# A change to a kernel

A Trainium2 kernel in Tile for eight cores. Each change is traced through the code before it is run; then its result is given, and at the end why.

## The inputs

From the reference program:

~~~python
kernel_name = 'mk_perceiver_d1_seqx_r4_c0166e'
~~~

The reference program's inputs, by name, type and shape, before any split over the cores:

~~~text
x: bfloat16 [8, 64, 256]
ctx_768: bfloat16 [8, 1601, 192]
L0_xattn_Wq: bfloat16 [256, 1024]
L0_xattn_Wk: bfloat16 [192, 1024]
L0_xattn_Wv: bfloat16 [192, 1024]
L0_xattn_Wo: bfloat16 [1024, 256]
L0_xattn_bo: bfloat16 [256]
L0_attn_norm_w: bfloat16 [256]
L0_attn_x_proj_w: bfloat16 [144, 256]
L0_attn_dt_proj_w: bfloat16 [256, 16]
L0_attn_dt_proj_b: bfloat16 [256]
L0_attn_A_log: bfloat16 [256, 64]
L0_attn_D: bfloat16 [256]
L0_attn_out_proj_w: bfloat16 [256, 256]
L0_ffn_weight: bfloat16 [256, 256]
L0_ffn_bias: bfloat16 [256]
~~~

## The kernel

This version passes the check below.

~~~python
import math
from concourse import mybir
BF = mybir.dt.bfloat16
F = mybir.dt.float32
I32 = mybir.dt.int32
ACT = mybir.ActivationFunctionType
OP = mybir.AluOpType
AX = mybir.AxisListType
KT = 13
LAST = 1601 - 12 * 128
NQ = 32
PW = 416
C0 = 16
def input_shard_spec():
    b = ("core_a", "core_b", "hbm")
    return {"x": (b, None, None), "ctx_768": (b, None, None)}
def kernel(tc, ins, outs):
    nc = tc.nc
    V, S, G, T = nc.vector, nc.scalar, nc.gpsimd, nc.tensor
    out = outs[0]
    sb_cm = tc.sbuf_pool(name="sb", bufs=1)
    sb = sb_cm.__enter__()
    ps_cm = tc.psum_pool(name="ps", bufs=1)
    ps = ps_cm.__enter__()
    tiles = {}
    def tl(shape, dt, name):
        if name not in tiles:
            tiles[name] = sb.tile(shape, dt, name=name)
        return tiles[name]
    def pt(shape, dt, name, tag="gen", bufs=3):
        return ps.tile(shape, dt, name=name, tag=tag, bufs=bufs)
    S.preload_act_table_set("natural_log_exp_and_others")
    x_in = tl([64, 256], BF, "x_in")
    ctx = tl([128, 6, PW], BF, "ctx")
    ctxl = tl([LAST, 200], BF, "ctxl")
    wq = tl([128, 2, 1024], BF, "wq")
    wk = tl([96, 2, 1024], BF, "wk")
    wv = tl([96, 2, 1024], BF, "wv")
    wo = tl([128, 8, 256], BF, "wo")
    bo = tl([1, 256], BF, "bo")
    nw = tl([128, 2], BF, "nw")
    xpd = tl([16, 256], BF, "xpd")
    xbc = tl([128, 256], BF, "xbc")
    dtw = tl([128, 2, 16], BF, "dtw")
    dtb = tl([1, 256], BF, "dtb")
    alog = tl([128, 2, 64], BF, "alog")
    dD = tl([128, 2], BF, "dD")
    opw = tl([128, 2, 256], BF, "opw")
    fw = tl([128, 2, 256], BF, "fw")
    fb = tl([1, 256], BF, "fb")
    idf = tl([128, 128], F, "idf")
    V.memset(idf[:], 0.0)
    G.affine_select(out=idf[:], in_=idf[:], compare_op=OP.not_equal, fill=1.0, base=0,
                    pattern=[[-1, 128]], channel_multiplier=1)
    idb = tl([128, 128], BF, "idb")
    G.tensor_copy(idb[:], idf[:])
    zeros = tl([128, 512], BF, "zeros")
    V.memset(zeros[:], 0.0)
    eps = tl([128, 3], F, "eps")
    V.memset(eps[:, 2:3], -math.log(7.5))
    V.memset(eps[:, 0:1], 1e-5)
    V.memset(eps[:, 1:2], 1e-11)
    V.memset(ctx[:, :, C0 - 1:C0], 1.0)
    V.memset(ctx[:, :, C0 + 384:C0 + 385], 1.0)
    V.memset(ctxl[:, 0:1], 1.0)
    ones1 = tl([1, 64], BF, "ones1")
    V.memset(ones1[:], 1.0)
    idd = tl([64, 2, 64], F, "idd")
    G.tensor_copy(idd[:], idf[0:64, 0:64].unsqueeze(1).to_broadcast([64, 2, 64]))
    onec = tl([128, 1], F, "onec")
    V.memset(onec[:], 1.0)
    def row(nm):
        return ins[nm][:].rearrange("(o d) -> o d", o=1)
    cx = ins["ctx_768"]
    main = cx[0, 0:1536, :].rearrange("(p t) c -> p (t c)", p=128)
    D = nc.sync.dma_start
    D(out=x_in[:], in_=ins["x"][0, :, :])
    D(out=wk[:], in_=ins["L0_xattn_Wk"][:, :].rearrange("(k p) f -> p k f", p=96))
    D(out=wq[:], in_=ins["L0_xattn_Wq"][:, :].rearrange("(k p) f -> p k f", p=128))
    for i in range(2):
        D(out=ctx[:, 3 * i:3 * i + 3, C0:C0 + 384],
          in_=main[:, 1152 * i:1152 * i + 1152].rearrange("p (t c) -> p t c", c=384))
    D(out=ctxl[:, 1:193], in_=cx[0, 1536:1601, :])
    D(out=xpd[:], in_=ins["L0_attn_x_proj_w"][0:16, :])
    D(out=xbc[:], in_=ins["L0_attn_x_proj_w"][16:144, :])
    D(out=dtw[:], in_=ins["L0_attn_dt_proj_w"][:, :].rearrange("(k p) r -> p k r", p=128))
    D(out=opw[:], in_=ins["L0_attn_out_proj_w"][:, :].rearrange("(k p) d -> p k d", p=128))
    with nc.allow_non_contiguous_dma(reason="small vectors"):
        D(out=nw[:], in_=ins["L0_attn_norm_w"][:].rearrange("(k p) -> p k", p=128))
        D(out=dD[:], in_=ins["L0_attn_D"][:].rearrange("(k p) -> p k", p=128))
    D(out=wv[:], in_=ins["L0_xattn_Wv"][:, :].rearrange("(k p) f -> p k f", p=96))
    D(out=wo[:], in_=ins["L0_xattn_Wo"][:, :].rearrange("(k p) d -> p k d", p=128))
    D(out=bo[:], in_=row("L0_xattn_bo"))
    D(out=dtb[:], in_=row("L0_attn_dt_proj_b"))
    D(out=alog[:], in_=ins["L0_attn_A_log"][:, :].rearrange("(k p) n -> p k n", p=128))
    D(out=fw[:], in_=ins["L0_ffn_weight"][:, :].rearrange("(k p) d -> p k d", p=128))
    D(out=fb[:], in_=row("L0_ffn_bias"))
    def ctx_rows(kt, n, aug):
        if kt == 12:
            return ctxl[0:n, 0:193] if aug else ctxl[0:n, 1:193]
        o = C0 + 192 * (kt % 2)
        if not aug:
            return ctx[0:n, kt // 2, o:o + 192]
        return ctx[0:n, kt // 2, o - 1:o + 192] if kt % 2 == 0 else ctx[0:n, kt // 2, o:o + 193]
    def rows_of(kt):
        return 128 if kt < 12 else LAST
    order = tc.manual_schedule(engines={mybir.EngineType.PE})
    order.__enter__()
    st1 = tl([64, 6], F, "st1")
    V.bn_stats(st1[:], x_in[:])
    mv1 = tl([64, 2], F, "mv1")
    V.bn_aggr(mv1[:], st1[:])
    rs1 = tl([64, 1], F, "rs1")
    S.activation(rs1[:], mv1[:, 1:2], ACT.Ln, bias=eps[0:64, 0:1])
    S.activation(rs1[:], rs1[:], ACT.Exp, scale=-0.5)
    xn1 = tl([64, 256], BF, "xn1")
    V.tensor_scalar(xn1[:], x_in[:], mv1[:, 0:1], rs1[:], op0=OP.subtract, op1=OP.mult)
    warm = pt([128, 512], F, "warm")
    for _ in range(6):
        T.matmul(warm[:], lhsT=zeros[:, 0:128], rhs=zeros[:], start=True, stop=True)
    px = pt([128, 2, 64], BF, "px")
    for k in range(2):
        T.transpose(px[:, k, :], xn1[:, k * 128:(k + 1) * 128], idb[0:64, 0:64])
    xn1T = tl([128, 2, 64], BF, "xn1T")
    V.tensor_copy(xn1T[:], px[:])
    wkT = tl([128, 8, 192], BF, "wkT")
    for g in range(2):
        pw = pt([128, 4, 192], BF, "pw")
        for i in range(4):
            hp = 4 * g + i
            for k in range(2):
                T.transpose(pw[:, i, k * 96:(k + 1) * 96], wk[:, k, hp * 128:(hp + 1) * 128], idb[0:96, 0:96])
        (S.copy if g else V.tensor_copy)(wkT[:, 4 * g:4 * g + 4, :], pw[:])
    pq = pt([128, 8, 64], F, "pq")
    for hp in range(8):
        for k in range(2):
            T.matmul(pq[:, hp, :], lhsT=wq[:, k, hp * 128:(hp + 1) * 128], rhs=xn1T[:, k, :],
                     start=(hp == 0 and k == 0), stop=(k == 1), skip_group_check=True)
    qT = tl([128, 8, 64], BF, "qT")
    S.copy(qT[:, 0:4], pq[:, 0:4])
    S.copy(qT[:, 4:8], pq[:, 4:8])
    ctxT = tl([96, 2, KT * 128], BF, "ctxT")
    def ctx_transpose(k0, k1):
        pc = pt([96, 2, 4, 128], BF, "pc")
        for kt in range(k0, k1):
            n = rows_of(kt)
            for k in range(2):
                T.transpose(pc[:, k, kt - k0, 0:n], ctx_rows(kt, n, False)[:, k * 96:(k + 1) * 96], idb[0:n, 0:n])
        for k in range(2):
            for lo, hi, w in ((k0, min(k1, 12), 128), (max(k0, 12), k1, LAST)):
                if lo < hi:
                    src = pc[:, k, lo - k0:hi - k0, 0:w]
                    dst = ctxT[:, k, lo * 128:lo * 128 + (hi - lo) * w].rearrange("p (a b) -> p a b", b=w)
                    V.tensor_copy(dst, src)
    ctx_transpose(0, 4)
    qt = [tl([96, 2, 2, 8, NQ], BF, "qt%d" % i) for i in range(2)]
    for k in range(2):
        for h2 in range(2):
            pqt = pt([96, 8, 64], F, "pqt")
            r = slice(h2 * 64, h2 * 64 + 64)
            for hp in range(8):
                T.matmul(pqt[:, hp, :], lhsT=wkT[r, hp, k * 96:(k + 1) * 96], rhs=qT[r, hp, :],
                         start=(hp == 0), stop=True, skip_group_check=True)
            for i in range(2):
                (V.tensor_copy if h2 else S.copy)(qt[i][:, k, h2], pqt[:, :, i * NQ:(i + 1) * NQ])
    ctx_transpose(4, 6)
    def prep_scan_weights():
        nwf = tl([128, 2], F, "nwf")
        G.tensor_copy(nwf[:], nw[:])
        xbcT = tl([128, 2, 128], BF, "xbcT")
        pp = pt([128, 2, 128], BF, "pp")
        for k in range(2):
            T.transpose(pp[:, k, :], xbc[:, k * 128:(k + 1) * 128], idb[:])
        for k in range(2):
            V.tensor_scalar(xbcT[:, k, :], pp[:, k, :], nwf[:, k:k + 1], None, op0=OP.mult)
        yield
        dtwT = tl([16, 256], BF, "dtwT")
        pd = pt([16, 2, 128], BF, "pd")
        for k in range(2):
            T.transpose(pd[:, k, :], dtw[:, k, :], idb[:])
        V.tensor_copy(dtwT[:], pd[:].rearrange("p k d -> p (k d)"))
        yield
        wdl = tl([128, 2, 256], BF, "wdl")
        pl = pt([128, 2, 256], F, "pl")
        for k in range(2):
            T.matmul(pl[:, k, :], lhsT=xpd[:, k * 128:(k + 1) * 128], rhs=dtwT[:], start=True, stop=True,
                     skip_group_check=True)
        for k in range(2):
            V.tensor_scalar(wdl[:, k, :], pl[:, k, :], nwf[:, k:k + 1], None, op0=OP.mult)
        yield
        opwT = tl([128, 2, 256], BF, "opwT")
        po = pt([128, 2, 256], BF, "po")
        for k in range(2):
            for o in range(2):
                T.transpose(po[:, k, o * 128:(o + 1) * 128], opw[:, o, k * 128:(k + 1) * 128], idb[:])
        dDf = tl([128, 2], F, "dDf")
        G.tensor_copy(dDf[:], dD[:])
        for k in range(2):
            V.tensor_scalar(opwT[:, k, :], po[:, k, :], dDf[:, k:k + 1], None, op0=OP.mult)
        opwp = tl([128, 2, 2, 128], BF, "opwp")
        for o in range(2):
            for h in range(2):
                for f in range(2):
                    src = opw[:, o, f * 128:f * 128 + 128].rearrange("p (r h w j) -> p h w r j", r=4, h=2, w=2)[:, h]
                    G.tensor_copy(opwp[:, o, h, f * 64:f * 64 + 64].rearrange("p (w r j) -> p w r j", w=2, r=4), src)
        yield
        opwS = tl([128, 2, 256], BF, "opwS")
        pn = pt([128, 2, 256], BF, "pn")
        for k in range(2):
            for o in range(2):
                T.transpose(pn[:, k, o * 128:(o + 1) * 128], opwp[:, o, k, :], idb[:])
        V.tensor_copy(opwS[:], pn[:])
        expA = tl([128, 2, 64], BF, "expA")
        S.activation(expA[:], alog[:], ACT.Exp)
        m16 = tl([128, 16], BF, "m16")
        m8 = tl([128, 8], BF, "m8")
        mrh = tl([128, 8], BF, "mrh")
        mg = tl([128, 8], F, "mg")
        with nc.allow_low_precision(reason="zeros and ones"):
            V.tensor_reduce(m16[:], idf[:].rearrange("p (g j) -> p j g", g=8), axis=AX.X, op=OP.add)
            V.tensor_reduce(m8[:], idf[:].rearrange("p (g j) -> p j g", g=16), axis=AX.X, op=OP.add)
            V.tensor_reduce(mrh[:], idf[:].rearrange("p (g j) -> p g j", g=8), axis=AX.X, op=OP.add)
        V.tensor_reduce(mg[:], idf[:].rearrange("p (h g j) -> p g h j", h=2, g=8), axis=AX.XY, op=OP.add)
        mk1 = tl([128, 16, 34], BF, "mk1")
        mk2 = tl([128, 8, 32], BF, "mk2")
        G.tensor_copy(mk1[:], m16[:].unsqueeze(2).to_broadcast([128, 16, 34]))
        G.tensor_copy(mk2[:], m8[:].unsqueeze(2).to_broadcast([128, 8, 32]))
        expAm = tl([128, 2, 8, 64], BF, "expAm")
        for f in range(2):
            G.tensor_tensor(expAm[:, f], expA[:, f].unsqueeze(1).to_broadcast([128, 8, 64]),
                            mrh[:].unsqueeze(2).to_broadcast([128, 8, 64]), op=OP.mult)
        for i in range(2):
            G.memset(tl([128, 4, 128], BF, "lb%d" % i)[:], 0.0)
            G.memset(tl([128, 4, 153], BF, "cbd%d" % i)[:], 0.0)
            G.memset(tl([128, 128], BF, "u%d" % i)[:], 0.0)
            G.memset(tl([128, 2, 34], BF, "dtr%d" % i)[:], 1e36)
    def quantize(src, p, nb, dst, tag):
        am = tl([p, nb], F, "am" + tag)
        V.tensor_reduce(am[:], src, axis=AX.X, op=OP.max, apply_absolute_value=True)
        sc = tl([p, nb], F, "sc" + tag)
        V.tensor_scalar(sc[:], am[:], 1.0 / 7.5, 1e-30, op0=OP.mult, op1=OP.max)
        rc = tl([p, nb], F, "rc" + tag)
        V.reciprocal(rc[:], sc[:])
        v = tl([p, nb, 32], F, "v" + tag)
        V.tensor_tensor(v[:], src, rc[:].unsqueeze(2).to_broadcast([p, nb, 32]), op=OP.mult)
        to_grid(v, p, nb, sc, dst, tag)
    def to_grid(v, p, nb, sc, dst, tag):
        m = tl([p, nb, 32], F, "m" + tag)
        V.tensor_scalar(m[:].bitcast(I32), v[:].bitcast(I32), 0x7F800000, None, op0=OP.bitwise_and)
        V.tensor_scalar(m[:], m[:], 1.0, 1.5 * 2.0 ** 20, op0=OP.max, op1=OP.mult)
        V.scalar_tensor_tensor(v[:], v[:], -(2.0 ** -20), m[:], op0=OP.add, op1=OP.add)
        V.tensor_tensor(v[:], v[:], m[:], op=OP.subtract)
        V.tensor_tensor(dst, v[:], sc[:].unsqueeze(2).to_broadcast([p, nb, 32]), op=OP.mult)
    def prep_ffn_weights():
        wd = tl([128, 2, 256], BF, "wd")
        quantize(fw[:].rearrange("p k (b e) -> p (k b) e", e=32), 128, 16,
                 wd[:].rearrange("p k (b e) -> p (k b) e", e=32), "w")
        yield
        wdT = tl([128, 2, 256], BF, "wdT")
        po = pt([128, 2, 256], BF, "po")
        for k in range(2):
            for o in range(2):
                T.transpose(po[:, k, o * 128:(o + 1) * 128], wd[:, o, k * 128:(k + 1) * 128], idb[:])
        V.tensor_copy(wdT[:], po[:])
    den = tl([128, 8], F, "den")
    def new_u():
        return [pt([128, 2, 256], F, "U", tag="u", bufs=2) for _ in range(2)]
    def ucol(kt):
        return slice(1, 194) if kt % 2 else slice(0, 193)
    def attend(i, work=None, first=0):
        U = new_u()
        p, work = {}, work or iter(())
        def scores(kt):
            n = rows_of(kt)
            if i == 0 and kt in (3, 5):
                ctx_transpose(*((6, 10) if kt == 3 else (10, 13)))
            s = pt([128, 512], F, "s", tag="s", bufs=3)
            for k in range(2):
                T.matmul(s[0:n, :], lhsT=ctxT[:, k, kt * 128:kt * 128 + n],
                         rhs=qt[i][:, k].rearrange("p a b q -> p (a b q)"), start=(k == 0), stop=(k == 1))
            p[kt] = sb.tile([128, 512], BF, name="p", bufs=4)
            S.activation(p[kt][0:n, :], s[0:n, :], ACT.Exp, scale=0.125)
        for kt in range(-2, KT):
            if kt + 2 < KT:
                scores(kt + 2)
            if kt < 0:
                continue
            if kt >= first:
                next(work, None)
            n = rows_of(kt)
            for j in range(4):
                T.matmul(U[j // 2][:, j % 2, ucol(kt)], lhsT=p[kt][0:n, j * 128:(j + 1) * 128],
                         rhs=ctx_rows(kt, n, True), start=(kt == 0 and j % 2 == 0), stop=(kt == KT - 1),
                         skip_group_check=True)
        for _ in work:
            pass
        return U
    def attend_max(i):
        U = new_u()
        for j in range(4):
            qcols = qt[i][:].rearrange("p k a b q -> p k (a b q)")
            mx = tl([128, 4], F, "rowmax")
            sp = []
            for b in range(4):
                w = min(512, 1601 - 512 * b)
                s = pt([128, 512], F, "smax", tag="gen" if b < 3 else "s", bufs=3)
                for k in range(2):
                    T.matmul(s[:, 0:w], lhsT=qcols[:, k, j * 128:(j + 1) * 128],
                             rhs=ctxT[:, k, 512 * b:512 * b + w], start=(k == 0), stop=(k == 1))
                V.tensor_reduce(mx[:, b:b + 1], s[:, 0:w], axis=AX.X, op=OP.max)
                sp.append(s)
            nm = tl([128, 1], F, "nm")
            V.tensor_reduce(nm[:], mx[:], axis=AX.X, op=OP.max)
            V.tensor_scalar(nm[:], nm[:], -0.125, None, op0=OP.mult)
            pr = tl([128, 1601], BF, "pr")
            for b in range(4):
                w = min(512, 1601 - 512 * b)
                S.activation(pr[:, 512 * b:512 * b + w], sp[b][:, 0:w], ACT.Exp, bias=nm[:], scale=0.125)
            for kt in range(KT):
                n = rows_of(kt)
                pp = pt([128, 128], BF, "pp", tag="s", bufs=3)
                T.transpose(pp[0:n, :], pr[:, kt * 128:kt * 128 + n], idb[:])
                p = tl([128, 128], BF, "pT%d" % (kt % 2))
                V.tensor_copy(p[0:n, :], pp[0:n, :])
                T.matmul(U[j // 2][:, j % 2, ucol(kt)], lhsT=p[0:n, :], rhs=ctx_rows(kt, n, True),
                         start=(kt == 0 and j % 2 == 0), stop=(kt == KT - 1), skip_group_check=True)
        return U
    x1 = tl([64, 256], F, "x1")
    lnT = tl([128, 2, 2, 64], BF, "lnT")
    yx = tl([128, 2, 2, 64], BF, "yx")
    def finish_attention(i, U):
        rows = slice(i * NQ, (i + 1) * NQ)
        rden = tl([128, 4], F, "rden%d" % i)
        un = [tl([128, 2, 192], BF, "un%d%d" % (i, b)) for b in range(2)]
        for b in range(2):
            dd = den[:, i * 4 + 2 * b:i * 4 + 2 * b + 2]
            V.tensor_reduce(dd, U[b][:, :, 0:194:193], axis=AX.X, op=OP.add)
            V.reciprocal(rden[:, 2 * b:2 * b + 2], dd)
        for jj in range(2):
            V.tensor_scalar(un[0][:, jj, :], U[0][:, jj, 1:193], rden[:, jj:jj + 1], None, op0=OP.mult)
            S.activation(un[1][:, jj, :], U[1][:, jj, 1:193], ACT.Copy, scale=rden[:, 2 + jj:3 + jj])
        uT = tl([96, 2, 16, NQ], BF, "uTa%d" % i)
        for k in range(2):
            yield
            pu = pt([96, 4, 128], BF, "pu")
            for j in range(4):
                T.transpose(pu[:, j, :], un[j // 2][:, j % 2, k * 96:(k + 1) * 96], idb[:])
            (S.copy if k and i else V.tensor_copy)(uT[:, k].rearrange("p h q -> p (h q)"),
                                             pu[:].rearrange("p a b -> p (a b)"))
        yield
        poT = pt([128, 8, NQ], F, "poT")
        for k in range(2):
            for hp in range(8):
                for h2 in range(2):
                    h = 2 * hp + h2
                    T.matmul(poT[h2 * 64:h2 * 64 + 64, hp, :], lhsT=wv[:, k, h * 64:(h + 1) * 64],
                             rhs=uT[:, k, h2 * 8 + hp, :], start=(k == 0 and hp == 0), stop=(k == 1),
                             skip_group_check=True)
        oT = tl([128, 8, NQ], BF, "oT%d" % i)
        V.tensor_copy(oT[:], poT[:])
        yield
        p1 = pt([64, 256], F, "p1")
        T.matmul(p1[rows], lhsT=ones1[:, 0:NQ], rhs=bo[:], start=True, stop=False)
        T.matmul(p1[rows], lhsT=idb[0:64, rows], rhs=x_in[:], start=False, stop=False)
        for hp in range(8):
            T.matmul(p1[rows], lhsT=oT[:, hp, :], rhs=wo[:, hp, :], start=False, stop=(hp == 7))
        tiles["p1"] = p1
    def scan_front(i, p1):
        rows = slice(i * NQ, (i + 1) * NQ)
        n = str(i)
        st = tl([64, 6], F, "st2")
        V.bn_stats(st[rows], p1[rows])
        mv = tl([64, 2], F, "mv2")
        V.bn_aggr(mv[rows], st[rows])
        fac = tl([64, 2], F, "fac")
        S.activation(fac[rows, 1:2], mv[rows, 1:2], ACT.Ln, bias=eps[rows, 1:2], scale=1.0 + 1e-6)
        S.activation(fac[rows, 0:1], mv[rows, 1:2], ACT.Ln, bias=eps[rows, 0:1])
        S.activation(fac[rows], fac[rows], ACT.Exp, scale=-0.5)
        xr = tl([64, 256], BF, "xr")
        V.tensor_scalar(xr[rows], p1[rows], mv[rows, 0:1], fac[rows, 1:2], op0=OP.subtract, op1=OP.mult)
        S.copy(x1[rows], p1[rows])
        ln2 = tl([64, 256], BF, "ln2")
        G.tensor_scalar(ln2[rows], x1[rows], mv[rows, 0:1], fac[rows, 0:1], op0=OP.subtract, op1=OP.mult)
        yield
        yield
        yield
        px = pt([128, 2, NQ], BF, "pxr")
        for k in range(2):
            T.transpose(px[:, k, :], xr[rows, k * 128:(k + 1) * 128], idb[rows, rows])
        xrT = tl([128, 2, NQ], BF, "xrT" + n)
        V.tensor_copy(xrT[:], px[:])
        wdl, xbcT = tiles["wdl"], tiles["xbcT"]
        yield
        pdt = pt([128, 2, NQ], F, "pdt")
        for kk in range(2):
            T.matmul(pdt[:, kk, :], lhsT=dtb[:, kk * 128:(kk + 1) * 128], rhs=ones1[:, 0:NQ],
                     start=(kk == 0), stop=False, skip_group_check=True)
            for k in range(2):
                T.matmul(pdt[:, kk, :], lhsT=wdl[:, k, kk * 128:(kk + 1) * 128], rhs=xrT[:, k, :],
                         start=False, stop=(k == 1), skip_group_check=True)
        pbc = pt([128, 128], F, "pbc")
        for h in range(2):
            for k in range(2):
                T.matmul(pbc[h * 64:h * 64 + NQ, 0:64], lhsT=xrT[:, k, :], rhs=xbcT[:, k, 0:64],
                         start=(k == 0), stop=(k == 1), skip_group_check=True)
        for h in range(2):
            for k in range(2):
                T.matmul(pbc[h * 64:h * 64 + 64, 64:64 + NQ], lhsT=xbcT[:, k, 64:128], rhs=xrT[:, k, :],
                         start=(k == 0), stop=(k == 1), skip_group_check=True)
        az = tl([128, 2, NQ], F, "az" + n)
        S.activation(az[:], pdt[:], ACT.Abs)
        S.activation(az[:], az[:], ACT.Exp, scale=-1.0)
        S.activation(az[:], az[:], ACT.Ln, bias=1.0)
        dtr = tiles["dtr" + n]
        o = 1 - i
        V.scalar_tensor_tensor(dtr[:, :, 1:NQ + 1 - o], pdt[:, :, o:], 0.0, az[:, :, o:], op0=OP.max, op1=OP.add)
        dt = tl([128, 2, NQ], BF, "dt" + n)
        V.scalar_tensor_tensor(dt[:], pdt[:], 0.0, az[:], op0=OP.max, op1=OP.add)
        xw = tl([128, 2, NQ], BF, "xw" + n)
        G.tensor_tensor(xw[:], xrT[:], nw[:].unsqueeze(2).to_broadcast([128, 2, NQ]), op=OP.mult)
        uT = tl([128, 2, NQ], BF, "uT" + n)
        V.tensor_tensor(uT[:], dt[:], xw[:], op=OP.mult)
        yield
        yield
        pu = pt([128, 2, 128], BF, "puu")
        for h in range(2):
            for f in range(2):
                T.transpose(pu[h * 64:h * 64 + NQ, f, :], uT[:, f, :], idb[:])
        u = tiles["u" + n]
        for h in range(2):
            r = slice(h * 64, h * 64 + NQ)
            V.tensor_copy(u[r].rearrange("p (g j) -> p g j", j=16),
                          pu[r].rearrange("p f (r h j) -> p (f r) h j", h=2, j=16)[:, :, h, :])
        lb, cbd, mg = tiles["lb" + n], tiles["cbd" + n], tiles["mg"]
        for h in range(2):
            r = slice(h * 64, h * 64 + NQ)
            V.tensor_tensor(lb[r, :, h * 64:h * 64 + 64], pbc[r, 0:64].unsqueeze(1).to_broadcast([NQ, 4, 64]),
                            mg[r, 0:4].unsqueeze(2).to_broadcast([NQ, 4, 64]), op=OP.mult)
        for h in range(2):
            r = slice(h * 64, h * 64 + 64)
            S.copy(cbd[r].rearrange("p g (a b) -> p g a b", b=17)[:, :, 0:8, h * 8],
                   pbc[r, 64:64 + NQ].rearrange("p (g t) -> p g t", g=4))
        yield
        pl = pt([128, 2, NQ], BF, "pl2")
        for k in range(2):
            T.transpose(pl[:, k, :], ln2[rows, k * 128:(k + 1) * 128], idb[rows, rows])
        for k in range(2):
            S.copy(lnT[:, k, :, rows], pl[:, k, :].unsqueeze(1).to_broadcast([128, 2, NQ]))
    def scan(i, between=None):
        n = str(i)
        seg = NQ + i
        mk1, mk2, expAm = tiles["mk1"], tiles["mk2"], tiles["expAm"]
        dtr, u, lb, cbd = tiles["dtr" + n], tiles["u" + n], tiles["lb" + n], tiles["cbd" + n]
        rows = slice(i * NQ, (i + 1) * NQ)
        H = tl([128, 128, seg], BF, "H" + n)
        yR = pt([128, 128], F, "yR")
        def outputs(lo, hi):
            for t in range(8):
                for g in range(4):
                    T.matmul(yR[g * 32:g * 32 + 32, lo:hi], lhsT=cbd[:, g, t * 16:t * 16 + 32],
                             rhs=H[:, lo:hi, g * 8 + t + i], start=(t == 0 and lo == 0), stop=(t == 7),
                             skip_group_check=True, tile_position=(0, g * 32))
        for q in range(4):
            f, w = q // 2, q % 2
            E = V if q == 0 and i else G
            bd1 = sb.tile([128, 8, 34], BF, name="bd1", bufs=2)
            E.tensor_tensor(bd1[:, :, 0:seg], mk1[:, w * 8:w * 8 + 8, 0:seg],
                            dtr[:, f, 0:seg].unsqueeze(1).to_broadcast([128, 8, seg]), op=OP.mult)
            bd2 = sb.tile([128, 8, 4, 8], BF, name="bd2", bufs=2)
            uv = u[:, f * 64:f * 64 + 64].rearrange("p (r w j) -> p w r j", r=4, w=2)[:, w]
            E.tensor_tensor(bd2[:], mk2[:].rearrange("p t (r j) -> p t r j", r=4),
                            uv.unsqueeze(1).to_broadcast([128, 8, 4, 8]), op=OP.mult)
            for r in range(4):
                d0 = q * 32 + r * 8
                pa = pt([128, 8, seg], F, "pa", tag="s", bufs=3)
                T.matmul(pa[:], lhsT=expAm[:, f, 2 * r:2 * r + 2, :].rearrange("p h n -> p (h n)"),
                         rhs=bd1[:, :, 0:seg], start=True, stop=True)
                e = sb.tile([128, 8 * seg], BF, name="e", bufs=4)
                S.activation(e[:], pa[:].rearrange("p d t -> p (d t)"), ACT.Exp, scale=-1.0)
                pb = pt([128, 8, seg], F, "pb", tag="u", bufs=2)
                if i:
                    T.matmul(pb[:, :, 0], lhsT=idb[:], rhs=tiles["H0"][:, d0:d0 + 8, NQ - 1],
                             start=True, stop=True, skip_group_check=True)
                for g in range(4):
                    T.matmul(pb[:, :, i + g * 8:i + g * 8 + 8].rearrange("p d t -> p t d"), lhsT=lb[:, g, :],
                             rhs=bd2[:, :, r, :], start=(g == 0 and not i), stop=True, skip_group_check=True)
                V.tensor_tensor_scan(H[:, d0:d0 + 8, :].rearrange("p d t -> p (d t)"), e[:],
                                     pb[:].rearrange("p d t -> p (d t)"), 0.0, op0=OP.mult, op1=OP.add)
            if q == 0 and between:
                between()
            if q == 2:
                outputs(0, 96)
        outputs(96, 128)
        yS = tl([128, 128], BF, "yS")
        V.tensor_copy(yS[:], yR[:])
        pyt = pt([128, 128], BF, "pyt")
        T.transpose(pyt[:], yS[:], idb[:])
        for c in range(2):
            (S.copy if c else V.tensor_copy)(
                yx[:, :, c, rows].rearrange("p h (g t) -> p h g t", g=4),
                pyt[:].rearrange("p (g x h t) -> p x h g t", x=2, h=2, t=8)[:, 0])
    mine = tl([64, 256], BF, "mine")
    px = []
    def terms(w, lhs, stop=False):
        m = w.shape[0]
        T.matmul(px[0][:], lhsT=lhs.rearrange("p c q -> p (c q)"), rhs=w, start=False, stop=stop, skip_group_check=True)
        for c in range(2):
            T.matmul(px[1][c * 64:c * 64 + 64, :], lhsT=lhs[:, c, :], rhs=w[:, c * 128:(c + 1) * 128],
                     start=False, stop=stop, skip_group_check=True)
    def finish_early():
        px[:] = [pt([128, 256], F, "px2", tag="gen", bufs=3), pt([128, 128], F, "px2h", tag="gen", bufs=3)]
        T.matmul(px[0][:], lhsT=idd[:].rearrange("p c q -> p (c q)"), rhs=x1[:], start=True, stop=False,
                 skip_group_check=True)
        for c in range(2):
            T.matmul(px[1][c * 64:c * 64 + 64, :], lhsT=idd[:, c, :], rhs=x1[:, c * 128:(c + 1) * 128],
                     start=True, stop=False, skip_group_check=True)
        for k in range(2):
            terms(tiles["opwT"][:, k, :], lnT[:, k])
    def finish():
        for k in range(2):
            terms(tiles["opwS"][:, k, :], yx[:, k], stop=(k == 1))
        st = tl([128, 6], F, "st3")
        V.bn_stats(st[:], px[0][:])
        mv = tl([128, 2], F, "mv3")
        V.bn_aggr(mv[:], st[:])
        lv = tl([128, 1], F, "lv3")
        rs = tl([128, 2], F, "rs3")
        S.activation(lv[:], mv[:, 1:2], ACT.Ln, bias=eps[:, 0:1])
        S.activation(rs[:, 0:1], lv[:], ACT.Exp, scale=-0.5, bias=eps[:, 2:3])
        S.activation(rs[:, 1:2], lv[:], ACT.Exp, scale=-0.5)
        v = tl([128, 4, 32], F, "vx")
        V.tensor_scalar(v[:].rearrange("p b e -> p (b e)"), px[1][:], mv[:, 0:1], None, op0=OP.subtract)
        am = tl([128, 4], F, "amx")
        V.tensor_reduce(am[:], v[:], axis=AX.X, op=OP.max, apply_absolute_value=True)
        sc = tl([128, 4], F, "scx")
        V.tensor_scalar(sc[:], am[:], rs[:, 0:1], 1e-30, op0=OP.mult, op1=OP.max)
        rc = tl([128, 4], F, "rcx")
        V.reciprocal(rc[:], sc[:])
        V.scalar_tensor_tensor(v[:], v[:], rs[:, 1:2], rc[:].unsqueeze(2).to_broadcast([128, 4, 32]),
                               op0=OP.mult, op1=OP.mult)
        xd = tl([128, 4, 32], BF, "xd")
        to_grid(v, 128, 4, sc, xd[:], "x")
        pxd = pt([128, 2, 64], BF, "pxd")
        T.transpose(pxd[:].rearrange("p c q -> p (c q)"), xd[:].rearrange("p b e -> p (b e)"), idb[:])
        xdT = tl([128, 2, 64], BF, "xdT")
        V.tensor_copy(xdT[:], pxd[:])
        res = px[0][0:64, :]
        T.matmul(res, lhsT=ones1[:], rhs=fb[:], start=False, stop=False, skip_group_check=True)
        for k in range(2):
            T.matmul(res, lhsT=xdT[:, k, :], rhs=tiles["wdT"][:, k, :], start=False, stop=(k == 1),
                     skip_group_check=True)
        V.tensor_copy(mine[:], res)
    def after_attention(i, U):
        yield from finish_attention(i, U)
        yield from scan_front(i, tiles["p1"])
    def run(work):
        for _ in work:
            pass
    def prep():
        yield from prep_scan_weights()
        yield from prep_ffn_weights()
    U0 = attend(0, prep(), 2)
    tail = after_attention(0, U0)
    next(tail)
    U1 = attend(1, tail, 1)
    order.__exit__(None, None, None)
    run(after_attention(1, U1))
    okd = tl([128, 8], F, "okd")
    V.tensor_scalar(okd[:], den[:], 1e-18, None, op0=OP.is_ge)
    V.scalar_tensor_tensor(okd[:], den[:], 1e18, okd[:], op0=OP.is_le, op1=OP.mult)
    okm = tl([128, 1], F, "okm")
    V.tensor_reduce(okm[:], okd[:], axis=AX.X, op=OP.min)
    pok = pt([1, 1], F, "pok")
    T.matmul(pok[:], lhsT=okm[:], rhs=onec[:], start=True, stop=True)
    oki = tl([1, 1], I32, "oki")
    V.tensor_copy(oki[:], pok[:])
    scan(0)
    scan(1, finish_early)
    finish()
    good = nc.values_load(oki[0:1, 0:1], min_val=0, max_val=128)
    with tc.If(good < 128, preferred_fallthrough_block=False):
        for i in range(2):
            run(after_attention(i, attend_max(i)))
            scan(i, finish_early if i else None)
        finish()
    ps_cm.__exit__(None, None, None)
    every = tl([64, 8, 256], BF, "every")
    with tc.collective(replica_groups=[list(range(8))], shared_outs=[every[:]], sems=1) as cc:
        (recv,) = cc.sems
        cc.remote_dma_broadcast_einops(every[:], mine[:], remote_sem=recv, repeat="R p f -> S p R f")
        cc.wait_inc(recv, 16, acquire=[every[:]])
    nc.sync.dma_start(out=out[:, :, :].rearrange("b q d -> q b d"), in_=every[:])
    sb_cm.__exit__(None, None, None)
~~~

## The check

Each version is built for the chip and then run in the instruction-level simulator with its race detector on. The run must end, and the outputs must be finite and agree with the reference within bounds. A version can fail by a data race, a semaphore race, a deadlock, NaN or inf, wrong values, a read of memory that it has not written, or a refusal by the build. The simulator fills memory that was never written with NaN and refuses most reads of bytes that still belong to an earlier tile. Tile gives a tile its slot at its first write; tiles of one tag take their slots in the order in which the code first writes them, while other ready work may be reordered; a deadlock over slots is found when the kernel is built. The race detector takes semaphore waits and drains, with what follows from them, as order. Queue order serves between TensorE's matmuls and transposes, except in the row-tile case below; on another engine it does not order a compute instruction's write after an earlier compute instruction's read, whatever the distance. It also counts as data races, when nothing orders them, two engines on one PSUM bank and 32-partition quadrant, reads included; two matmuls from different row tiles of one tiling mode into one bank and quadrant; and two Pool instructions in which different Q7 cores both read or both write the same 16 partitions, the cores being counted from each operand's start partition. A wait on an engine's compute instruction covers its earlier compute instructions. Most reads of SBUF or PSUM bytes last written under another tensor's name are refused, padding included.

## Change 1, to the kernel above

~~~diff
--- before.py
+++ after.py
@@ -65,8 +65,6 @@
     V.memset(ctxl[:, 0:1], 1.0)
     ones1 = tl([1, 64], BF, "ones1")
     V.memset(ones1[:], 1.0)
-    idd = tl([64, 2, 64], F, "idd")
-    G.tensor_copy(idd[:], idf[0:64, 0:64].unsqueeze(1).to_broadcast([64, 2, 64]))
     onec = tl([128, 1], F, "onec")
     V.memset(onec[:], 1.0)
     def row(nm):
@@ -131,14 +129,15 @@
             for k in range(2):
                 T.transpose(pw[:, i, k * 96:(k + 1) * 96], wk[:, k, hp * 128:(hp + 1) * 128], idb[0:96, 0:96])
         (S.copy if g else V.tensor_copy)(wkT[:, 4 * g:4 * g + 4, :], pw[:])
-    pq = pt([128, 8, 64], F, "pq")
-    for hp in range(8):
-        for k in range(2):
-            T.matmul(pq[:, hp, :], lhsT=wq[:, k, hp * 128:(hp + 1) * 128], rhs=xn1T[:, k, :],
-                     start=(hp == 0 and k == 0), stop=(k == 1), skip_group_check=True)
     qT = tl([128, 8, 64], BF, "qT")
-    S.copy(qT[:, 0:4], pq[:, 0:4])
-    S.copy(qT[:, 4:8], pq[:, 4:8])
+    for g in range(2):
+        pq = pt([128, 4, 64], F, "pq")
+        for i in range(4):
+            hp = 4 * g + i
+            for k in range(2):
+                T.matmul(pq[:, i, :], lhsT=wq[:, k, hp * 128:(hp + 1) * 128], rhs=xn1T[:, k, :],
+                         start=(i == 0 and k == 0), stop=(k == 1), skip_group_check=True)
+        (V.tensor_copy if g else S.copy)(qT[:, 4 * g:4 * g + 4], pq[:])
     ctxT = tl([96, 2, KT * 128], BF, "ctxT")
     def ctx_transpose(k0, k1):
         pc = pt([96, 2, 4, 128], BF, "pc")
@@ -154,16 +153,18 @@
                     V.tensor_copy(dst, src)
     ctx_transpose(0, 4)
     qt = [tl([96, 2, 2, 8, NQ], BF, "qt%d" % i) for i in range(2)]
+    later = []
     for k in range(2):
         for h2 in range(2):
-            pqt = pt([96, 8, 64], F, "pqt")
+            pqt = pt([96, 8, 64], F, "pqt", tag="s", bufs=3) if k else pt([96, 8, 64], F, "pqt")
             r = slice(h2 * 64, h2 * 64 + 64)
             for hp in range(8):
                 T.matmul(pqt[:, hp, :], lhsT=wkT[r, hp, k * 96:(k + 1) * 96], rhs=qT[r, hp, :],
                          start=(hp == 0), stop=True, skip_group_check=True)
-            for i in range(2):
-                (V.tensor_copy if h2 else S.copy)(qt[i][:, k, h2], pqt[:, :, i * NQ:(i + 1) * NQ])
-    ctx_transpose(4, 6)
+            (V.tensor_copy if h2 else S.copy)(qt[0][:, k, h2], pqt[:, :, 0:NQ])
+            later.append((qt[1][:, k, h2], pqt[:, :, NQ:2 * NQ]))
+    for dst, src in later:
+        V.tensor_copy(dst, src)
     def prep_scan_weights():
         nwf = tl([128, 2], F, "nwf")
         G.tensor_copy(nwf[:], nw[:])
@@ -210,6 +211,9 @@
             for o in range(2):
                 T.transpose(pn[:, k, o * 128:(o + 1) * 128], opwp[:, o, k, :], idb[:])
         V.tensor_copy(opwS[:], pn[:])
+        sel = tl([128, 2, 2, 4, 8], BF, "sel")
+        for c in range(2):
+            G.tensor_copy(sel[:, :, c], idf[:].rearrange("p (g x h t) -> p x h g t", x=2, h=2, t=8)[:, 0])
         expA = tl([128, 2, 64], BF, "expA")
         S.activation(expA[:], alog[:], ACT.Exp)
         m16 = tl([128, 16], BF, "m16")
@@ -263,17 +267,20 @@
                 T.transpose(po[:, k, o * 128:(o + 1) * 128], wd[:, o, k * 128:(k + 1) * 128], idb[:])
         V.tensor_copy(wdT[:], po[:])
     den = tl([128, 8], F, "den")
+    def run(work):
+        for _ in work:
+            pass
     def new_u():
         return [pt([128, 2, 256], F, "U", tag="u", bufs=2) for _ in range(2)]
     def ucol(kt):
         return slice(1, 194) if kt % 2 else slice(0, 193)
-    def attend(i, work=None, first=0):
+    def attend(i, work=None, first=0, drain=True):
         U = new_u()
         p, work = {}, work or iter(())
         def scores(kt):
             n = rows_of(kt)
-            if i == 0 and kt in (3, 5):
-                ctx_transpose(*((6, 10) if kt == 3 else (10, 13)))
+            if i == 0 and kt in (2, 4, 7):
+                ctx_transpose(*{2: (4, 6), 4: (6, 10), 7: (10, 13)}[kt])
             s = pt([128, 512], F, "s", tag="s", bufs=3)
             for k in range(2):
                 T.matmul(s[0:n, :], lhsT=ctxT[:, k, kt * 128:kt * 128 + n],
@@ -292,8 +299,8 @@
                 T.matmul(U[j // 2][:, j % 2, ucol(kt)], lhsT=p[kt][0:n, j * 128:(j + 1) * 128],
                          rhs=ctx_rows(kt, n, True), start=(kt == 0 and j % 2 == 0), stop=(kt == KT - 1),
                          skip_group_check=True)
-        for _ in work:
-            pass
+        if drain:
+            run(work)
         return U
     def attend_max(i):
         U = new_u()
@@ -325,9 +332,11 @@
                 T.matmul(U[j // 2][:, j % 2, ucol(kt)], lhsT=p[0:n, :], rhs=ctx_rows(kt, n, True),
                          start=(kt == 0 and j % 2 == 0), stop=(kt == KT - 1), skip_group_check=True)
         return U
-    x1 = tl([64, 256], F, "x1")
+    x1T = tl([128, 2, 2, 64], F, "x1T")
     lnT = tl([128, 2, 2, 64], BF, "lnT")
     yx = tl([128, 2, 2, 64], BF, "yx")
+    mean = tl([128, 128], F, "mean")
+    V.memset(mean[:], 1.0 / 256)
     def finish_attention(i, U):
         rows = slice(i * NQ, (i + 1) * NQ)
         rden = tl([128, 4], F, "rden%d" % i)
@@ -339,14 +348,14 @@
         for jj in range(2):
             V.tensor_scalar(un[0][:, jj, :], U[0][:, jj, 1:193], rden[:, jj:jj + 1], None, op0=OP.mult)
             S.activation(un[1][:, jj, :], U[1][:, jj, 1:193], ACT.Copy, scale=rden[:, 2 + jj:3 + jj])
+        yield
         uT = tl([96, 2, 16, NQ], BF, "uTa%d" % i)
         for k in range(2):
-            yield
             pu = pt([96, 4, 128], BF, "pu")
             for j in range(4):
                 T.transpose(pu[:, j, :], un[j // 2][:, j % 2, k * 96:(k + 1) * 96], idb[:])
             (S.copy if k and i else V.tensor_copy)(uT[:, k].rearrange("p h q -> p (h q)"),
-                                             pu[:].rearrange("p a b -> p (a b)"))
+                                                   pu[:].rearrange("p a b -> p (a b)"))
         yield
         poT = pt([128, 8, NQ], F, "poT")
         for k in range(2):
@@ -357,44 +366,55 @@
                              rhs=uT[:, k, h2 * 8 + hp, :], start=(k == 0 and hp == 0), stop=(k == 1),
                              skip_group_check=True)
         oT = tl([128, 8, NQ], BF, "oT%d" % i)
-        V.tensor_copy(oT[:], poT[:])
-        yield
-        p1 = pt([64, 256], F, "p1")
-        T.matmul(p1[rows], lhsT=ones1[:, 0:NQ], rhs=bo[:], start=True, stop=False)
-        T.matmul(p1[rows], lhsT=idb[0:64, rows], rhs=x_in[:], start=False, stop=False)
-        for hp in range(8):
-            T.matmul(p1[rows], lhsT=oT[:, hp, :], rhs=wo[:, hp, :], start=False, stop=(hp == 7))
+        (S.copy if i else V.tensor_copy)(oT[:], poT[:])
+        yield
+        p1 = pt([128, 2, NQ], F, "p1")
+        for k in range(2):
+            ks = slice(k * 128, k * 128 + 128)
+            T.matmul(p1[:, k, :], lhsT=bo[:, ks], rhs=ones1[:, 0:NQ], start=(k == 0), stop=False, skip_group_check=True)
+            T.matmul(p1[:, k, :], lhsT=x_in[:, ks], rhs=idb[0:64, rows], start=False, stop=False, skip_group_check=True)
+        for k in range(2):
+            for hp in range(8):
+                T.matmul(p1[:, k, :], lhsT=wo[:, hp, k * 128:k * 128 + 128], rhs=oT[:, hp, :],
+                         start=False, stop=(hp == 7), skip_group_check=True)
         tiles["p1"] = p1
     def scan_front(i, p1):
         rows = slice(i * NQ, (i + 1) * NQ)
         n = str(i)
-        st = tl([64, 6], F, "st2")
-        V.bn_stats(st[rows], p1[rows])
-        mv = tl([64, 2], F, "mv2")
-        V.bn_aggr(mv[rows], st[rows])
-        fac = tl([64, 2], F, "fac")
-        S.activation(fac[rows, 1:2], mv[rows, 1:2], ACT.Ln, bias=eps[rows, 1:2], scale=1.0 + 1e-6)
-        S.activation(fac[rows, 0:1], mv[rows, 1:2], ACT.Ln, bias=eps[rows, 0:1])
-        S.activation(fac[rows], fac[rows], ACT.Exp, scale=-0.5)
-        xr = tl([64, 256], BF, "xr")
-        V.tensor_scalar(xr[rows], p1[rows], mv[rows, 0:1], fac[rows, 1:2], op0=OP.subtract, op1=OP.mult)
-        S.copy(x1[rows], p1[rows])
-        ln2 = tl([64, 256], BF, "ln2")
-        G.tensor_scalar(ln2[rows], x1[rows], mv[rows, 0:1], fac[rows, 0:1], op0=OP.subtract, op1=OP.mult)
-        yield
-        yield
-        yield
-        px = pt([128, 2, NQ], BF, "pxr")
-        for k in range(2):
-            T.transpose(px[:, k, :], xr[rows, k * 128:(k + 1) * 128], idb[rows, rows])
+        xs = tl([128, 2, NQ], F, "xs" + n)
+        S.copy(xs[:], p1[:])
+        G.tensor_copy(x1T[:, :, :, rows], xs[:].unsqueeze(2).to_broadcast([128, 2, 2, NQ]))
+        yield
+        pm = pt([128, NQ], F, "pm")
+        for k in range(2):
+            T.matmul(pm[:], lhsT=mean[:], rhs=xs[:, k], start=(k == 0), stop=(k == 1))
+        c = tl([128, 2, NQ], F, "cen" + n)
+        V.tensor_tensor(c[:], xs[:], pm[:].unsqueeze(1).to_broadcast([128, 2, NQ]), op=OP.subtract)
+        sq = tl([128, 2, NQ], F, "sq" + n)
+        V.tensor_tensor(sq[:], c[:], c[:], op=OP.mult)
+        yield
+        pv = pt([128, NQ], F, "pv")
+        for k in range(2):
+            T.matmul(pv[:], lhsT=mean[:], rhs=sq[:, k], start=(k == 0), stop=(k == 1))
+        f2 = tl([128, NQ], F, "f2" + n)
+        S.activation(f2[:], pv[:], ACT.Ln, bias=eps[:, 1:2], scale=1.0 + 1e-6)
+        S.activation(f2[:], f2[:], ACT.Exp, scale=-0.5)
+        f1 = tl([128, NQ], F, "f1" + n)
+        S.activation(f1[:], pv[:], ACT.Ln, bias=eps[:, 0:1])
+        S.activation(f1[:], f1[:], ACT.Exp, scale=-0.5)
         xrT = tl([128, 2, NQ], BF, "xrT" + n)
-        V.tensor_copy(xrT[:], px[:])
+        V.tensor_tensor(xrT[:], c[:], f2[:].unsqueeze(1).to_broadcast([128, 2, NQ]), op=OP.mult)
+        lt = tl([128, 2, NQ], BF, "lt" + n)
+        G.tensor_tensor(lt[:], c[:], f1[:].unsqueeze(1).to_broadcast([128, 2, NQ]), op=OP.mult)
+        G.tensor_copy(lnT[:, :, :, rows], lt[:].unsqueeze(2).to_broadcast([128, 2, 2, NQ]))
         wdl, xbcT = tiles["wdl"], tiles["xbcT"]
+        yield
         yield
         pdt = pt([128, 2, NQ], F, "pdt")
         for kk in range(2):
             T.matmul(pdt[:, kk, :], lhsT=dtb[:, kk * 128:(kk + 1) * 128], rhs=ones1[:, 0:NQ],
                      start=(kk == 0), stop=False, skip_group_check=True)
+        for kk in range(2):
             for k in range(2):
                 T.matmul(pdt[:, kk, :], lhsT=wdl[:, k, kk * 128:(kk + 1) * 128], rhs=xrT[:, k, :],
                          start=False, stop=(k == 1), skip_group_check=True)
@@ -411,15 +431,26 @@
         S.activation(az[:], pdt[:], ACT.Abs)
         S.activation(az[:], az[:], ACT.Exp, scale=-1.0)
         S.activation(az[:], az[:], ACT.Ln, bias=1.0)
+        xw = tl([128, 2, NQ], BF, "xw" + n)
+        G.tensor_tensor(xw[:], xrT[:], nw[:].unsqueeze(2).to_broadcast([128, 2, NQ]), op=OP.mult)
+        dt = tl([128, 2, NQ], BF, "dt" + n)
+        V.scalar_tensor_tensor(dt[:], pdt[:], 0.0, az[:], op0=OP.max, op1=OP.add)
+        uT = tl([128, 2, NQ], BF, "uT" + n)
+        V.tensor_tensor(uT[:], dt[:], xw[:], op=OP.mult)
         dtr = tiles["dtr" + n]
         o = 1 - i
-        V.scalar_tensor_tensor(dtr[:, :, 1:NQ + 1 - o], pdt[:, :, o:], 0.0, az[:, :, o:], op0=OP.max, op1=OP.add)
-        dt = tl([128, 2, NQ], BF, "dt" + n)
-        V.scalar_tensor_tensor(dt[:], pdt[:], 0.0, az[:], op0=OP.max, op1=OP.add)
-        xw = tl([128, 2, NQ], BF, "xw" + n)
-        G.tensor_tensor(xw[:], xrT[:], nw[:].unsqueeze(2).to_broadcast([128, 2, NQ]), op=OP.mult)
-        uT = tl([128, 2, NQ], BF, "uT" + n)
-        V.tensor_tensor(uT[:], dt[:], xw[:], op=OP.mult)
+        V.tensor_copy(dtr[:, :, 1:NQ + 1 - o], dt[:, :, o:])
+        lb, cbd, mg = tiles["lb" + n], tiles["cbd" + n], tiles["mg"]
+        bs = tl([128, 64], BF, "bs" + n)
+        S.copy(bs[:], pbc[:, 0:64])
+        for h in range(2):
+            r = slice(h * 64, h * 64 + NQ)
+            G.tensor_tensor(lb[r, :, h * 64:h * 64 + 64], bs[r].unsqueeze(1).to_broadcast([NQ, 4, 64]),
+                            mg[r, 0:4].unsqueeze(2).to_broadcast([NQ, 4, 64]), op=OP.mult)
+        for h in range(2):
+            r = slice(h * 64, h * 64 + 64)
+            S.copy(cbd[r].rearrange("p g (a b) -> p g a b", b=17)[:, :, 0:8, h * 8],
+                   pbc[r, 64:64 + NQ].rearrange("p (g t) -> p g t", g=4))
         yield
         yield
         pu = pt([128, 2, 128], BF, "puu")
@@ -429,23 +460,10 @@
         u = tiles["u" + n]
         for h in range(2):
             r = slice(h * 64, h * 64 + NQ)
-            V.tensor_copy(u[r].rearrange("p (g j) -> p g j", j=16),
-                          pu[r].rearrange("p f (r h j) -> p (f r) h j", h=2, j=16)[:, :, h, :])
-        lb, cbd, mg = tiles["lb" + n], tiles["cbd" + n], tiles["mg"]
-        for h in range(2):
-            r = slice(h * 64, h * 64 + NQ)
-            V.tensor_tensor(lb[r, :, h * 64:h * 64 + 64], pbc[r, 0:64].unsqueeze(1).to_broadcast([NQ, 4, 64]),
-                            mg[r, 0:4].unsqueeze(2).to_broadcast([NQ, 4, 64]), op=OP.mult)
-        for h in range(2):
-            r = slice(h * 64, h * 64 + 64)
-            S.copy(cbd[r].rearrange("p g (a b) -> p g a b", b=17)[:, :, 0:8, h * 8],
-                   pbc[r, 64:64 + NQ].rearrange("p (g t) -> p g t", g=4))
-        yield
-        pl = pt([128, 2, NQ], BF, "pl2")
-        for k in range(2):
-            T.transpose(pl[:, k, :], ln2[rows, k * 128:(k + 1) * 128], idb[rows, rows])
-        for k in range(2):
-            S.copy(lnT[:, k, :, rows], pl[:, k, :].unsqueeze(1).to_broadcast([128, 2, NQ]))
+            (S.copy if h else V.tensor_copy)(
+                u[r].rearrange("p (g j) -> p g j", j=16),
+                pu[r].rearrange("p f (r h j) -> p (f r) h j", h=2, j=16)[:, :, h, :])
+        yield
     def scan(i, between=None):
         n = str(i)
         seg = NQ + i
@@ -453,8 +471,11 @@
         dtr, u, lb, cbd = tiles["dtr" + n], tiles["u" + n], tiles["lb" + n], tiles["cbd" + n]
         rows = slice(i * NQ, (i + 1) * NQ)
         H = tl([128, 128, seg], BF, "H" + n)
-        yR = pt([128, 128], F, "yR")
+        got = []
         def outputs(lo, hi):
+            if not got:
+                got.append(pt([128, 128], F, "yR"))
+            yR = got[0]
             for t in range(8):
                 for g in range(4):
                     T.matmul(yR[g * 32:g * 32 + 32, lo:hi], lhsT=cbd[:, g, t * 16:t * 16 + 32],
@@ -462,7 +483,7 @@
                              skip_group_check=True, tile_position=(0, g * 32))
         for q in range(4):
             f, w = q // 2, q % 2
-            E = V if q == 0 and i else G
+            E = V if q == 0 else G
             bd1 = sb.tile([128, 8, 34], BF, name="bd1", bufs=2)
             E.tensor_tensor(bd1[:, :, 0:seg], mk1[:, w * 8:w * 8 + 8, 0:seg],
                             dtr[:, f, 0:seg].unsqueeze(1).to_broadcast([128, 8, seg]), op=OP.mult)
@@ -472,12 +493,15 @@
                             uv.unsqueeze(1).to_broadcast([128, 8, 4, 8]), op=OP.mult)
             for r in range(4):
                 d0 = q * 32 + r * 8
-                pa = pt([128, 8, seg], F, "pa", tag="s", bufs=3)
+                pa = pt([128, 8, seg], F, "pa", tag="gen" if tiles["inside"] else "s", bufs=3)
                 T.matmul(pa[:], lhsT=expAm[:, f, 2 * r:2 * r + 2, :].rearrange("p h n -> p (h n)"),
                          rhs=bd1[:, :, 0:seg], start=True, stop=True)
                 e = sb.tile([128, 8 * seg], BF, name="e", bufs=4)
                 S.activation(e[:], pa[:].rearrange("p d t -> p (d t)"), ACT.Exp, scale=-1.0)
-                pb = pt([128, 8, seg], F, "pb", tag="u", bufs=2)
+                if tiles["inside"]:
+                    pb = pt([128, 8, seg], F, "pb")
+                else:
+                    pb = pt([128, 8, seg], F, "pb", tag="u", bufs=2)
                 if i:
                     T.matmul(pb[:, :, 0], lhsT=idb[:], rhs=tiles["H0"][:, d0:d0 + 8, NQ - 1],
                              start=True, stop=True, skip_group_check=True)
@@ -486,39 +510,38 @@
                              rhs=bd2[:, :, r, :], start=(g == 0 and not i), stop=True, skip_group_check=True)
                 V.tensor_tensor_scan(H[:, d0:d0 + 8, :].rearrange("p d t -> p (d t)"), e[:],
                                      pb[:].rearrange("p d t -> p (d t)"), 0.0, op0=OP.mult, op1=OP.add)
+                yield
             if q == 0 and between:
                 between()
             if q == 2:
                 outputs(0, 96)
         outputs(96, 128)
         yS = tl([128, 128], BF, "yS")
-        V.tensor_copy(yS[:], yR[:])
-        pyt = pt([128, 128], BF, "pyt")
-        T.transpose(pyt[:], yS[:], idb[:])
-        for c in range(2):
-            (S.copy if c else V.tensor_copy)(
-                yx[:, :, c, rows].rearrange("p h (g t) -> p h g t", g=4),
-                pyt[:].rearrange("p (g x h t) -> p x h g t", x=2, h=2, t=8)[:, 0])
+        V.tensor_copy(yS[:], got[0][:])
+        pyt = pt([128, 2, 2, NQ], F, "pyt")
+        T.matmul(pyt[:].rearrange("p h c t -> p (h c t)"), lhsT=yS[:],
+                 rhs=tiles["sel"][:].rearrange("p h c g t -> p (h c g t)"), start=True, stop=True)
+        V.tensor_copy(yx[:, :, :, rows], pyt[:])
     mine = tl([64, 256], BF, "mine")
     px = []
-    def terms(w, lhs, stop=False):
-        m = w.shape[0]
-        T.matmul(px[0][:], lhsT=lhs.rearrange("p c q -> p (c q)"), rhs=w, start=False, stop=stop, skip_group_check=True)
-        for c in range(2):
-            T.matmul(px[1][c * 64:c * 64 + 64, :], lhsT=lhs[:, c, :], rhs=w[:, c * 128:(c + 1) * 128],
-                     start=False, stop=stop, skip_group_check=True)
     def finish_early():
         px[:] = [pt([128, 256], F, "px2", tag="gen", bufs=3), pt([128, 128], F, "px2h", tag="gen", bufs=3)]
-        T.matmul(px[0][:], lhsT=idd[:].rearrange("p c q -> p (c q)"), rhs=x1[:], start=True, stop=False,
-                 skip_group_check=True)
-        for c in range(2):
-            T.matmul(px[1][c * 64:c * 64 + 64, :], lhsT=idd[:, c, :], rhs=x1[:, c * 128:(c + 1) * 128],
+        for k in range(2):
+            T.matmul(px[0][:, k * 128:k * 128 + 128], lhsT=x1T[:, k].rearrange("p c q -> p (c q)"), rhs=idf[:],
+                     start=(k == 0), stop=False, skip_group_check=True)
+            T.matmul(px[1][k * 64:k * 64 + 64, :], lhsT=x1T[:, k, 0, :], rhs=idf[:],
                      start=True, stop=False, skip_group_check=True)
-        for k in range(2):
-            terms(tiles["opwT"][:, k, :], lnT[:, k])
+        terms(tiles["opwT"], lnT, False)
+    def terms(w, lhs, stop):
+        for k in range(2):
+            T.matmul(px[0][:], lhsT=lhs[:, k].rearrange("p c q -> p (c q)"), rhs=w[:, k], start=False,
+                     stop=(stop and k == 1), skip_group_check=True)
+        for k in range(2):
+            for c in range(2):
+                T.matmul(px[1][c * 64:c * 64 + 64, :], lhsT=lhs[:, k, c, :], rhs=w[:, k, c * 128:(c + 1) * 128],
+                         start=False, stop=(stop and k == 1), skip_group_check=True)
     def finish():
-        for k in range(2):
-            terms(tiles["opwS"][:, k, :], yx[:, k], stop=(k == 1))
+        terms(tiles["opwS"], yx, True)
         st = tl([128, 6], F, "st3")
         V.bn_stats(st[:], px[0][:])
         mv = tl([128, 2], F, "mv3")
@@ -553,16 +576,19 @@
     def after_attention(i, U):
         yield from finish_attention(i, U)
         yield from scan_front(i, tiles["p1"])
-    def run(work):
-        for _ in work:
-            pass
     def prep():
         yield from prep_scan_weights()
         yield from prep_ffn_weights()
+    def both(*works):
+        for w in works:
+            yield from w
     U0 = attend(0, prep(), 2)
     tail = after_attention(0, U0)
     next(tail)
-    U1 = attend(1, tail, 1)
+    tiles["inside"] = True
+    scan0 = scan(0)
+    U1 = attend(1, both(tail, scan0), 1, False)
+    tiles["inside"] = False
     order.__exit__(None, None, None)
     run(after_attention(1, U1))
     okd = tl([128, 8], F, "okd")
@@ -574,14 +600,14 @@
     T.matmul(pok[:], lhsT=okm[:], rhs=onec[:], start=True, stop=True)
     oki = tl([1, 1], I32, "oki")
     V.tensor_copy(oki[:], pok[:])
-    scan(0)
-    scan(1, finish_early)
+    run(scan0)
+    run(scan(1, finish_early))
     finish()
     good = nc.values_load(oki[0:1, 0:1], min_val=0, max_val=128)
     with tc.If(good < 128, preferred_fallthrough_block=False):
         for i in range(2):
             run(after_attention(i, attend_max(i)))
-            scan(i, finish_early if i else None)
+            run(scan(i, finish_early if i else None))
         finish()
     ps_cm.__exit__(None, None, None)
     every = tl([64, 8, 256], BF, "every")
~~~

### Trace

1. Hunks in order.
- `idd` goes. The q projection splits into two `pq` [128,4,64] tiles (gen).
- `pqt` for k=1 moves to tag "s", and the `qt[1]` copies wait in `later`. `ctx_transpose(4,6)` moves into `scores(2)`.
- `sel` is new (Pool, from `idf`). `run` moves up and `attend` gains `drain`.
- `x1` becomes `x1T` and `mean` is new. `oT` may be copied by ScalarE. `p1` becomes feature-major [128,2,32].
- `scan_front` computes its statistics by matmul (`pm`, `pv`), and writes `xs`, `cen`, `f1`, `f2`, `lt`, `lnT`. `bs` is new, `lb` moves to Pool, `cbd` moves earlier, and the `u` copies split over V and S.
- `scan` becomes a generator with a late `yR`; `pa`/`pb` use gen while `inside`. `pyt` becomes a matmul with `sel`. `terms` and `finish_early` are reordered.
- Scan 0 starts inside `attend(1)`.

2. q projection. `hp = 4*g+i` covers 0..7, and each `pq` tile has one `start` at i=0, k=0. Under the PSUM page's `has_written` rule the first matmul clears the bank's bits and later columns overwrite on first touch, then add for k=1. The two copies fill `qT[:, 0:4]` and `qT[:, 4:8]`. Values agree with the old form.

3. `pqt` and slots. PSUM holds gen 3 + s 3 + u 2 = 8 banks. The k=0 pair sits in gen and the k=1 pair in s. Could the deferred `later` copies hold slots that the copies themselves need? They need only finished matmuls, so V frees all four. `s(0)` takes the third s slot and `s(1)` waits for the first k=1 copy. No cycle.

4. Context transposes. `scores(2)` does tiles 4–5, `scores(4)` does 6–9, `scores(7)` does 10–12. Tile 4 is first read in the scores matmul of `scores(4)`, tile 6 in `scores(6)`, tile 10 in `scores(10)`. Each comes after its write. `kt - k0` reaches at most 3, inside `pc`'s four blocks.

5. Work count in `attend(1)`. `next(tail)` stops at the first yield. Trips kt=1..9 then take the tail to its last yield: kt=3 does `p1` and `xs`, kt=4 `pm`, kt=5 `pv`, kt=7 `pdt`/`pbc`, kt=9 `puu`. At kt=10 the tail ends and scan 0 runs r=0; kt=11 and kt=12 run r=1 and r=2. So `dtr0`, `u0`, `lb0`, `cbd0` are traced before scan 0 reads them. With `inside` true, `pa` and `pb` use gen while `U1` holds both u slots. `run(scan0)` continues at r=3 with s and u, after `U1` is consumed by `run(after_attention(1, U1))`. No slot is asked of a holder that waits on it.

6. `p1` shape. `lhsT=bo[:, ks]` is [1,128] with rhs [1,32], giving [128,32]; `x_in[:, ks]` [64,128] with `idb[0:64, rows]` [64,32] gives the transposed residual; `wo[:, hp, ks]` with `oT` gives the rest. Only k=0's bias matmul has `start`, and k=1's columns find clear bits and overwrite. All operands begin at row 0. This closes well.

7. Statistics. `mean` is 1/256 everywhere and two K=128 matmuls sum 256 features, so `pm` holds the mean on every partition, and `pv` the variance. The DVE instruction `c` has one PSUM input, `pm`, and SBUF `xs`. Pool reads only `xs`, `c`, `f1`, `lt`, all SBUF. Legal.

8. `bs`. Is everything `S.copy(bs[:], pbc[:, 0:64])` reads written? The writers of columns 0:64 are `T.matmul(pbc[h * 64:h * 64 + NQ, 0:64], ...)`, with NQ = 32 and lhsT `xrT[:, k, :]` 32 columns wide. For h=0 they write partitions 0–31, for h=1 partitions 64–95. The other loop writes `pbc[h * 64:h * 64 + 64, 64:64 + NQ]`: all 128 partitions, but columns 64–95 only.
So partitions 32–63 and 96–127 at columns 0–63 receive nothing under the name `pbc`. The copy takes all 128 partitions. Could the matmul fill the rest of the quadrant? M=32 ends exactly at a quadrant, and the Trainium skill (PSUM) says that `first_mm` clears bits over the written quadrants only, not data. Quadrants 1 and 3 are untouched at these columns.

9. What lies there? `pbc` takes a gen slot that earlier full-height gen tiles such as `warm`, `pq` or `px` used. The unwritten bytes are either an earlier tile's or never written in the run; both readings are refused. The old code read only `pbc[r, 0:64]` with `r = slice(h * 64, h * 64 + NQ)`, exactly the written rows, so this read is new. That `lb` uses only `bs[r]` on good rows does not help: the copy itself reads the bad rows, on every schedule.

10. `lb` on Pool. For h=1 the operands start at partition 64, so Q7 cores 0–1 serve partitions that cores 4–5 zeroed in the `lb` memset. The statement of the check counts two such Pool instructions, in which different Q7 cores both write the same 16 partitions, as a data race when nothing orders them. The `lb` tile dependency is visible to Tile, which generates the semaphores; whether an unrelated neighbour such as `xw`, reading the same partitions by cores 4–5, is also ordered cannot be settled from the printed lines. This is a possible race, not a certain one.

11. `u` copies. V takes partitions 0–31 and S takes 64–95 of `pu`: different quadrants, both transposed into before. `dtr` now takes bf16 `dt`: the same values, since `dtr` is itself bf16, and with o=1 for i=0, 31 columns go to 1..31, as before.

12. `sel`, `pyt`. `sel` [p,h,c,g,t] selects `p = g*32 + x*16 + h*8 + t` at x=0, equal to the old rearranged copy, duplicated over c. `yS` as lhsT gives the transpose's selected columns. 128 fp32 columns fit a bank.

13. Late slots. In `scan(1)`, `px` holds two gen slots from q=0 and `yR` takes the third at q=2; `yS` frees it before `pyt`, and `pyt` frees it before `pxd`. No deadlock. `finish_early` sets `start` once in `px[0]` and once per 64-partition half of `px[1]`; the second `px[0]` half finds clear bits.

14. Weighing. Build-time slot order closes in steps 3, 5 and 13. The Pool core question is only possible. The read of `pbc[:, 0:64]` over 64 unwritten partitions is certain, in the first tail, at kt=7 of `attend(1)`. The forecast is a refusal for reading PSUM bytes that `pbc` never wrote.

Verdict before the run: it reads memory that it has not written, or goes out of bounds (chance of passing: 4 in 100).

### Result

The version read memory that it had not written, or went out of bounds.

~~~text
concourse.bass_interp.WorkerFailure: Worker process crashed during simulation: 1 (exit code 1), 2 (exit code 1), 3 (exit code 1), 4 (exit code 1), 5 (exit code 1), 6 (exit code 1), 7 (exit code 1), 8 (exit code 1)
Worker 1 raised RuntimeError: Attempt to read data for psum tensor pbc_730 (id: 55) accessed memory that's potentially conflicting with
- pn_427 (line 31, id: 30)
- pu_583 (line 31, 
~~~

## Trying a fix

Steps 8 and 9 found this: `pbc_730` (id 55) is `pbc`, whose unwritten rows at columns 0 to 63 lie over bytes of `pn_427` (id 30) and `pu_583`; the message is cut after that. The copy into `bs` has to take only the two written row bands.

~~~diff
--- before.py
+++ after.py
@@ -443,5 +443,7 @@
         lb, cbd, mg = tiles["lb" + n], tiles["cbd" + n], tiles["mg"]
         bs = tl([128, 64], BF, "bs" + n)
-        S.copy(bs[:], pbc[:, 0:64])
+        for h in range(2):
+            r = slice(h * 64, h * 64 + NQ)
+            S.copy(bs[r], pbc[r, 0:64])
         for h in range(2):
             r = slice(h * 64, h * 64 + NQ)
~~~

Each copy now reads 32 rows that the `pbc` matmuls wrote, and `lb` reads just those rows of `bs`, so the refusal goes. No tile or slot is added. What stays open is what the early stop hid: the Pool writes of `lb` at start partition 64 against its memset, and the scan started inside `attend(1)`. The Pool dependency on one tile should be ordered, so a pass is more likely than not. Chance of passing: 69 in 100.

The patched version read memory that it had not written, or went out of bounds.

~~~text
concourse.bass_interp.WorkerFailure: Worker process crashed during simulation: 1 (exit code 1), 2 (exit code 1), 3 (exit code 1), 4 (exit code 1), 5 (exit code 1), 6 (exit code 1), 7 (exit code 1), 8 (exit code 1)
Worker 1 raised RuntimeError: Attempt to read data for sbuf tensor H0_791 (id: 121) accessed memory that's uninitialized
(The other workers' errors are in this exception's `raised`, and on stderr.)
~~~

### A second try, on top of the first

The first fault is gone: the message now names `H0_791` (id 121), which `pbc` had hidden. By step 5, scan 0 is advanced three times in `attend(1)`, so `H0[:, 0:24]` is written. But `both(tail, scan0)` is held by no name outside `attend`. With `drain` False it is left suspended in `yield from w`, and Python closes it when `attend` returns, which closes `scan0` too. `run(scan0)` then traces nothing, and `H0[:, 24:128]` and scan 0's half of `yx` are never written. The scan 1 matmul over `tiles["H0"][:, d0:d0 + 8, NQ - 1]` at r=3 reads columns 24 to 31. The line of the change is the `attend(1, both(tail, scan0), 1, False)` call. The chained generator has to outlive it and be run to its end.

~~~diff
--- before.py
+++ after.py
@@ -590,5 +590,6 @@
     tiles["inside"] = True
     scan0 = scan(0)
-    U1 = attend(1, both(tail, scan0), 1, False)
+    rest = both(tail, scan0)
+    U1 = attend(1, rest, 1, False)
     tiles["inside"] = False
     order.__exit__(None, None, None)
@@ -603,5 +604,5 @@
     oki = tl([1, 1], I32, "oki")
     V.tensor_copy(oki[:], pok[:])
-    run(scan0)
+    run(rest)
     run(scan(1, finish_early))
     finish()
~~~

`rest` keeps scan 0 suspended at its third yield, so `run(rest)` resumes at r=3 and writes the other 104 columns of `H0`, and `yR` and `yx`. That newly traced part asks for s and u slots after `U1` has been consumed, and `yR` and `pyt` take gen slots before `px` does, so the slot order should close. Open are bounds on the values, and a race in the Pool writes of `lb`; neither looks likely. Chance of passing: 80 in 100.

The patched version passed the check.

The run confirms both patches together: the checker accepts the 32-row copies, and `H0` is written before scan 1 reads it. It proves neither patch alone sufficient, and the patched version was not run on a chip. Holding the chained generator in `rest` cures the lost scan: `run(rest)` traces what was missing. It adds no order by hand and keeps scan 0's early start; only the single `bs` copy becomes two.

## Why change 1 failed

Two rules decide the case. The checker refuses most reads of bytes last written under another tensor's name, this copy's among them; that comes from the statement of the check. The kernel before the change read columns 0–63 of `pbc` as `pbc[r, 0:64]` with 32-row `r`, exactly the written rows.

The second rule is Python's: closing a suspended generator also closes the one it delegates to with `yield from`, and a later loop over a closed generator yields nothing. Before the change, `scan(0)` was a plain call that ran to its end, so `H0` and the i=0 columns of `yx` were complete before scan 1 and `finish` read them.

On a chip the stale rows would land in rows of `bs` that nothing uses, since `lb` takes `bs[r]` alone, so by the code only the checker objects to that copy. The lost scan is different: its unwritten bytes are used by scan 1 and `finish`, so the outputs would rest on whatever lay there.

The trace in hindsight. Step 8 decided the first refusal, with step 9 saying why the bytes are refused; the message confirms earlier tiles in the slot.

Step 9 gives `warm`, `pq` and `px` as examples of earlier tiles. The message names others, and nothing in it makes the step false.

Step 5 is false in "`run(scan0)` continues at r=3": with the call as the change wrote it, scan 0 ends after r=2 and `run(scan0)` traces nothing. The first try's run showed this once the first fault was gone. Step 14 relies on step 5 for the slot order only, and its forecast of the first refusal stands.

Step 10's Pool doubt concerns lines that the patched version keeps. That version passed the race detector, which settles nothing about the chip.

To carry over. When a copy out of a PSUM tile replaces sliced reads, compare its partition range with the rows each matmul wrote in those columns, since gaps hold an earlier tile's bytes or were never written. When a generator is to be resumed later, check that every generator suspended in a `yield from` it is still referenced, or closing that one closes it too.
